# A change to a kernel

A Trainium2 kernel in raw Bass. Each change is traced through the code before it is run; then its result is given, and at the end why.

## The inputs

The reference program's inputs, by name, type and shape:

~~~text
x: float32 [32, 128, 128]
cond_256: float32 [32, 32]
cond_64: float32 [32, 64]
L0_cond_input_basis: float32 [32, 128]
L0_cond_mode_to_rank: float32 [32, 64]
L0_cond_output_basis: float32 [64, 128]
L0_attn_W_q: float32 [128, 128]
L0_attn_W_k: float32 [128, 128]
L0_attn_W_v: float32 [128, 128]
L0_attn_W_o: float32 [128, 128]
L0_attn_gn_weight: float32 [128]
L0_attn_gn_bias: float32 [128]
L0_cond2_rms_w: float32 [128]
L0_cond2_wg_W: float32 [128, 8]
L0_cond2_wg_b: float32 [8]
L0_cond2_gg_W: float32 [32, 8]
L0_cond2_gg_b: float32 [8]
L0_cond2_W1: float32 [8, 128, 256]
L0_cond2_b1: float32 [8, 256]
L0_cond2_W2: float32 [8, 256, 256]
L0_cond2_b2: float32 [8, 256]
L0_cond2_W3: float32 [8, 256, 128]
L0_cond2_b3: float32 [8, 128]
L0_ffn_w_gate: float32 [8, 128]
L0_ffn_W1: float32 [8, 128, 512]
L0_ffn_b1: float32 [8, 512]
L0_ffn_W2: float32 [8, 512, 128]
L0_ffn_b2: float32 [8, 128]
L1_cond_Wqkv: float32 [384, 128]
L1_cond_bqkv: float32 [384]
L1_cond_Wout: float32 [128, 128]
L1_cond_bout: float32 [128]
L1_cond_Wc1: float32 [128, 160]
L1_cond_bc1: float32 [128]
L1_cond_Wc2: float32 [16, 128]
L1_cond_bc2: float32 [16]
L1_cond_We1: float32 [128, 32]
L1_cond_be1: float32 [128]
L1_cond_We2: float32 [128, 128]
L1_cond_be2: float32 [128]
L1_cond_ln_g: float32 [128]
L1_cond_ln_b: float32 [128]
L1_attn_Wq: float32 [128, 1024]
L1_attn_Wk: float32 [128, 1024]
L1_attn_Wv: float32 [128, 1024]
L1_attn_Wb: float32 [128, 8]
L1_attn_Wa: float32 [128, 8]
L1_attn_A_log: float32 [8]
L1_attn_dt_bias: float32 [8]
L1_attn_Wg: float32 [128, 1024]
L1_attn_o_norm_w: float32 [128]
L1_attn_Wo: float32 [1024, 128]
L1_attn_W_fc: float32 [128, 512]
L1_attn_W_proj: float32 [512, 128]
L1_cond2_q_right: float32 [4, 32]
L1_cond2_spectral_gate: float32 [1, 1, 1, 32]
L1_ffn_W_in: float32 [128, 512]
L1_ffn_b_in: float32 [512]
L1_ffn_W_out: float32 [512, 128]
L1_ffn_b_out: float32 [128]
~~~

## The kernel

This version passes the check below. Parts that the changes do not touch are left out, as marked.

~~~python
from contextlib import ExitStack
import concourse.bass as bass
import numpy as np
from concourse import mybir
B = 32
T = 128
D = 128
GB = 4
GROUPS = B // GB
GT = GB * T
NE = 8
HALVES = 2
# ... lines 13 to 19 left out
AX = mybir.AxisListType
class Chain:
    def __init__(self, eng, sem):
        self.eng, self.sem, self.base, self.n = eng, sem, 0, 0
    def turn(self, it, per_turn, before=0):
        self.base, self.n = it * per_turn + before, 0
# ... lines 26 to 36 left out
    def sb(self, name, shape, dt=F32):
        return self.ctx.enter_context(self.nc.sbuf_tensor(f"{self.stage}_{name}", shape, dt))
# ... lines 39 to 56 left out
        last = nc.vector.max(g["t8"][:, b, :], g["p"][:, b, :])
# ... lines 58 to 61 left out
        last = nc.vector.match_replace(g["rest"][:, b, :], g["t8"][:, b, :], g["p"][:, b, :], 0.0)
# ... lines 63 to 73 left out
def mixing_basis(nc, w, c, start_loads):
    K, R = 32, 64
    with ExitStack() as ctx:
        m = Memory(nc, ctx, "basis")
        a = m.sb("a", [R + K, R])
        cols = m.sb("cols", [R + K, R])
# ... lines 80 to 96 left out
        gram, folded, picked, spread, moved, products, sums, gate_rows, gate_bias, roots, chain, done = (
# ... lines 98 to 116 left out
                nc.tensor.matmul(gb_ps[:], w["ones"][0:K, :], gg[:].rearrange("p b e -> p (b e)"), start=True, stop=False)
                nc.tensor.matmul(gb_ps[:], w["ones"][0:1, :], brow[:].rearrange("p b e -> p (b e)"),
                                 start=False, stop=True).then_inc(gate_bias, 1)
                with pe.Fori(0, R // 2 + 1) as turn:
                    pe.wait_ge(picked, turn + 1)
                    nc.tensor.matmul(row_ps[:].rearrange("p c r -> p (c r)"), w["ones"][0:R, 0:R + K],
                                     diag[:].rearrange("p c r -> p (c r)"), start=True, stop=True).then_inc(spread, 1)
                pe.wait_ge(products, 1)
                nc.tensor.matmul(sum_ps[:], w["ones"][0:K, 0:K], prod[:], start=True, stop=True).then_inc(sums, 1)
# ... lines 126 to 173 left out
def retention(nc, w, c, dram):
    NH, HQ = 16, 4
    K, R = 32, 64
    EPS_GN, EPS_RMS = 1e-5, 1e-6
    with ExitStack() as ctx:
        m = Memory(nc, ctx, "ret")
        xT = m.sb("xT", [128, 2, GT])
# ... lines 181 to 185 left out
        kT = m.sb("kT", [128, 2, GT])
# ... lines 187 to 203 left out
        xa = m.ps("xa", [128, GT])
        tb = m.ps("tb", [128, GT])
        x_in = [m.sem(f"x_in{i}") for i in range(2)]
# ... lines 207 to 221 left out
        with nc.Block() as block:
# ... lines 223 to 257 left out
            def _(pe):
# ... lines 259 to 273 left out
                def scores(u, half, b):
                    if b == 0:
                        pe.wait_ge(k_kept, u + 1)
                        pe.wait_ge(qm_made, u + 1)
                    pe.wait_ge(raw_kept, u * GB + b + 1)
                    pe.wait_ge(p_made, (u * GB + b) * HD + HD)
                    for i in range(HQ):
                        rows = slice(i * 32, (i + 1) * 32)
                        nc.tensor.matmul(s_ps[i][:], kT[rows, half, b * T:(b + 1) * T], qm[rows, half, :, b * T:(b + 1) * T],
                                         start=True, stop=True).then_inc(s_made, 1)
# ... lines 284 to 308 left out
                        last = nc.tensor.matmul(tb[:, GB * NE + b:GB * NE + b + 1], sq[:, b * T:(b + 1) * T], w["ones"][:, 0:1],
                                                start=True, stop=True)
# ... lines 311 to 338 left out
            def _(act):
# ... lines 340 to 344 left out
                def keep_v(v, h):
                    act.wait_ge(v_made, v + 1)
                    for b in range(GB):
                        last = nc.scalar.copy(own_heads(vm[:, h, b, :]), xa[:, b * T:(b + 1) * T].rearrange("p (q k d) -> p k q d", q=HQ, k=HQ))
                    last.then_inc(v_kept, 1)
# ... lines 350 to 358 left out
                def norm(u, h):
                    act.wait_ge(affine, u + 1)
                    for b in range(GB):
                        last = nc.scalar.activation(yn[:, b * T:(b + 1) * T], y_ps[h][:, b * T:(b + 1) * T], ACT.Identity,
                                                    bias=shift[:, b:b + 1], scale=scale[:, b:b + 1])
                    last.then_inc(yn_kept, 1)
# ... lines 365 to 501 left out
SLOTS = 256
# ... lines 503 to 506 left out
def routing(nc, w, c, dram, stage):
    with ExitStack() as ctx:
        m = Memory(nc, ctx, f"route{stage}")
        kept = m.sb("kept", [128, NE, B])
# ... lines 511 to 532 left out
        kept_made, counted, marked, added, mapped, turned, rows_kept, chain = (
            m.sem(s) for s in ("kept_made", "counted", "marked", "added", "mapped", "turned", "rows_kept", "chain"))
        x_in = [m.sem(f"x_in{g}") for g in range(GROUPS)]
        stored = [m.sem(f"stored{i}") for i in range(2)]
        with nc.Block() as block:
# ... lines 538 to 549 left out
            def _(pe):
                def turn(g):
                    pe.wait_ge(x_in[g], 16)
                    if g >= 2:
                        pe.wait_ge(rows_kept, g - 1)
                    for b in range(GB):
                        last = nc.tensor.transpose(turn_ps[g % 2][:, b, :], c["x1T"][:, g, b * T:(b + 1) * T], w["ident"][:])
                    last.then_inc(turned, 1)
                pe.wait_ge(kept_made, 1)
                by_pair = kept[:].rearrange("p e b -> p (e b)")
                nc.tensor.matmul(count_ps[:, 0, :], w["ones"][:], by_pair, start=True, stop=True)
# ... lines 561 to 594 left out
                ch.link(nc.vector.tensor_tensor_scan(ends[:], w["ones"][:, 0:NE], tiles[:], 0.0, ALU.mult, ALU.add))
# ... lines 596 to 645 left out
def moe_first(nc, w, c, dram):
    HT, XR, WR = 2, 4, 5
    with ExitStack() as ctx:
# ... lines 649 to 651 left out
        xT = m.sb("xT", [128, 2, SLOTS])
# ... lines 653 to 661 left out
        turned, x_kept, staged, h1_made, h1_kept, h2_made, h2_kept, y_made, y_kept = (
# ... lines 663 to 669 left out
        with nc.Block() as block:
# ... lines 671 to 681 left out
            def _(pe):
                def turn(t):
                    pe.wait_ge(gathered[t % XR], 32 * (t // XR + 1))
                    if t >= 2:
                        pe.wait_ge(x_kept, t - 1)
                    for j in range(2):
                        last = nc.tensor.transpose(xT_ps[t % 2][:, j * 128:(j + 1) * 128], xg[:, t % XR, j * D:(j + 1) * D], w["ident"][:])
                    last.then_inc(turned, 1)
# ... lines 690 to 742 left out
            def _(dve):
# ... lines 744 to 753 left out
                def keep_y(t):
                    if t >= 2:
                        dve.wait_ge(stored[t % 2], 16 * (t // 2))
                    dve.wait_ge(y_made, t + 1)
                    nc.vector.tensor_tensor(y[:, t % 2, :, :], y_ps[t % 2][:, 0:2, :], b3(t).unsqueeze(1).to_broadcast([128, 2, D]),
                                            ALU.add).then_inc(y_kept, 1)
# ... lines 760 to 766 left out
def combine_first(nc, w, c, dram):
    YR = 8
    with ExitStack() as ctx:
# ... lines 770 to 777 left out
        mixed, turned, m_kept, stored, primed, chain = (m.sem(s) for s in ("mixed", "turned", "m_kept", "stored", "primed", "chain"))
        with nc.Block() as block:
# ... lines 780 to 790 left out
            def _(pe):
                def turn(u):
                    pe.wait_ge(mixed, (u + 1) * GB)
                    if u >= 2:
                        pe.wait_ge(m_kept, u - 1)
                    for b in range(GB):
                        last = nc.tensor.transpose(turn_ps[u % 2][:, b * T:(b + 1) * T], rows[:, u * GB + b, :], w["ident"][:])
                    last.then_inc(turned, 1)
# ... lines 799 to 832 left out
def moe_second(nc, w, c, dram):
    HT, XR, WR = 4, 4, 4
    with ExitStack() as ctx:
# ... lines 836 to 838 left out
        xT = m.sb("xT", [128, 2, SLOTS])
# ... lines 840 to 846 left out
        turned, x_kept, staged, h_made, h_kept, y_made, y_kept = (
# ... lines 848 to 853 left out
        with nc.Block() as block:
# ... lines 855 to 865 left out
            def _(pe):
                def turn(t):
                    pe.wait_ge(gathered[t % XR], 32 * (t // XR + 1))
                    if t >= 2:
                        pe.wait_ge(x_kept, t - 1)
                    for j in range(2):
                        last = nc.tensor.transpose(xT_ps[t % 2][:, j * 128:(j + 1) * 128], xg[:, t % XR, j * D:(j + 1) * D], w["ident"][:])
                    last.then_inc(turned, 1)
# ... lines 874 to 906 left out
            def _(dve):
# ... lines 908 to 917 left out
                def keep_y(t):
                    if t >= 2:
                        dve.wait_ge(stored[t % 2], 16 * (t // 2))
                    dve.wait_ge(y_made, t + 1)
                    nc.vector.tensor_tensor(y[:, t % 2, :, :], y_ps[t % 2][:, 0:2, :], b2(t).unsqueeze(1).to_broadcast([128, 2, D]),
                                            ALU.add).then_inc(y_kept, 1)
# ... lines 924 to 930 left out
def combine_second(nc, w, c, dram):
    YR = 8
    with ExitStack() as ctx:
# ... lines 934 to 941 left out
        mixed, turned, x_kept, padded, primed, chain = (m.sem(s) for s in ("mixed", "turned", "x_kept", "padded", "primed", "chain"))
# ... lines 943 to 984 left out
HEAD_DIM = 8
def field_basis(nc, w, c, dram):
    CD = 32
    with ExitStack() as ctx:
# ... lines 989 to 1003 left out
        first, r_kept, fp_made, var, root, normed, turned, turn_kept, logits, peak, exps, fa, stored, chain = (
            m.sem(s) for s in ("first", "r_kept", "fp_made", "var", "root", "normed", "turned", "turn_kept",
                               "logits", "peak", "exps", "fa", "stored", "chain"))
        with nc.Block() as block:
# ... lines 1008 to 1013 left out
            def _(pe):
# ... lines 1015 to 1018 left out
                nc.tensor.matmul(fp_ps[:], w["ones"][0:1, 0:B], w["be2"][:], start=False, stop=True).then_inc(fp_made, 1)
# ... lines 1020 to 1031 left out
            def _(dve):
# ... lines 1033 to 1051 left out
                ch.link(nc.vector.tensor_reduce(mx[:], fa_ps[:], AX.X, ALU.max))
# ... lines 1053 to 1056 left out
def field_attention(nc, w, c, dram):
    NH, HQ, GH = 16, 4, 8
    SCALE = HEAD_DIM ** -0.5
    EPS = 1e-6
    with ExitStack() as ctx:
        m = Memory(nc, ctx, "field")
        xT = m.sb("xT", [128, 2, GT])
        qT = m.sb("qT", [128, 2, GT])
        kT = m.sb("kT", [128, GT])
        km = m.sb("km", [128, 2, HQ, GT])
        v = m.sb("v", [128, GB, D])
        vm = m.sb("vm", [128, 2, GB, HQ * (D + 8)])
# ... lines 1069 to 1074 stand in the diff
        coh = m.sb("coh", [128, 2, GB, NH])
        nm = m.sb("nm", [128, 2, NH])
        zs = m.sb("zs", [128, 2, NH])
        rz = m.sb("rz", [128, 2, NH])
        fe = m.sb("fe", [128, 2, GB, NH, HEAD_DIM])
        p = m.sb("p", [128, 2, NH, T])
# ... lines 1081 to 1086 stand in the diff
        ms = m.sb("ms", [128, GB])
        r = m.sb("r", [128, GB])
# ... lines 1089 to 1101 left out
        xa = m.ps("xa", [128, GT])
        x_in = [m.sem(f"x_in{i}") for i in range(2)]
# ... lines 1104 to 1112 stand in the diff
        with nc.Block() as block:
            @block.sync
            def _(sp):
# ... lines 1116 to 1122 stand in the diff
                for g in range(GROUPS):
                    sp.dma_start(fab[:, g, :], dram["fa"][g * GB:(g + 1) * GB, :].rearrange("(o b) t -> o (b t)", o=1)
                                 .to_broadcast([128, GT])).then_inc(s["fa_in"], 16)
                sp.wait_ge(s["primed"], 1)
                sp.dma_start(dram["aT"][GROUPS + 1, :, :], aT[:]).then_inc(s["a_stored"], 16)
                sp.dma_start(dram["hT"][GROUPS + 1, :, :], hT[:]).then_inc(s["h_stored"], 16)
                with sp.Fori(0, TURNS) as it:
# ... lines 1130 to 1135 stand in the diff
                sp.wait_ge(s["g_kept"], 1)
                sp.dma_start(dram["beta"][1:GROUPS + 2, :, :].rearrange("g p c -> p g c"),
                             beta[:].rearrange("p g b h -> p g (b h)")).then_inc(s["be_stored"], 16)
                sp.wait_ge(s["al_out"], 1)
                sp.dma_start(dram["alpha"][1:GROUPS + 2, :, :].rearrange("g p t -> p g t"), alT[:]).then_inc(s["al_stored"], 16)
                for n in ("a_stored", "h_stored"):
                    sp.wait_ge(s[n], 16 * (GROUPS + 2))
                for n in ("be_stored", "al_stored"):
                    sp.wait_ge(s[n], 16)
                for half in range(2):
                    sp.wait_ge(x_in[half], 16 * (TURNS + 1))
            @block.gpsimd
            def _(pool):
# ... lines 1149 to 1156 stand in the diff
                        nc.gpsimd.tensor_tensor(own_heads(vm[:, h, b, :]), v[:, b, :].rearrange("p (q k d) -> p k q d", q=HQ, k=HQ),
                                                w["ones"][:].rearrange("p (q k d) -> p k q d", q=HQ, k=HQ), ALU.mult).then_inc(s["vm_made"], 1)
                def factor(n, r_slot, h, b, group):
                    pool.wait_ge(s["rz_made"], n + 1)
                    if group is not None:
                        pool.wait_ge(s["coh_kept"], group + 1)
                    wide = lambda ap: ap.unsqueeze(2).to_broadcast([128, NH, HEAD_DIM])
                    nc.gpsimd.tensor_tensor(fe[:, h, b, :, :], wide(rz[:, r_slot, :]), wide(coh[:, h, b, :]), ALU.mult).then_inc(s["fe_made"], 1)
# ... lines 1165 to 1172 stand in the diff
                def root(u):
                    pool.wait_ge(s["ba_kept"], u + 1)
# ... lines 1175 to 1178 left out
                pool.sem_inc(s["fe_made"], FE0)
# ... lines 1180 to 1183 left out
                pool.wait_ge(s["fa_in"], 16 * GROUPS)
                pool.sem_inc(s["vf_made"], 1)
                with pool.Fori(0, TURNS) as it:
                    for half in range(2):
# ... lines 1188 to 1202 stand in the diff
            def _(pe):
# ... lines 1204 to 1210 stand in the diff
                    nc.tensor.matmul(xa[:], w["WkT1"][:], xT[:, h, :], start=True, stop=True).then_inc(s["k_made"], 1)
                def project_v(h):
                    for b in range(GB):
                        last = nc.tensor.matmul(xa[:, b * T:(b + 1) * T], xT[:, h, b * T:(b + 1) * T], w["WvT1"][:], start=True, stop=True)
                    last.then_inc(s["v_made"], 1)
                def project_t(h):
# ... lines 1217 to 1231 stand in the diff
                        nc.tensor.matmul(s_ps[i][:], qT[rows, half, b * T:(b + 1) * T], km[rows, half, :, b * T:(b + 1) * T],
                                         start=True, stop=True).then_inc(s["s_made"], 1)
                def turn(n, slot, i):
                    pe.wait_ge(s["exps"], n * HQ + i + 1 + EXPS0)
                    pe.wait_ge(s["pt_kept"], n * HQ + i - 1 + TURNED0)
                    for k in range(HQ):
                        last = nc.tensor.transpose(pt_ps[i % 2][:, k, :], p[:, slot, i * HQ + k, :], w["ident"][:])
                    last.then_inc(s["turned"], 1)
                def values_before(n, slot, h, b):
                    pe.wait_ge(s["pt_kept"], n * HQ + TURNED0)
# ... lines 1242 to 1247 left out
                def turn_factors(u, h):
                    pe.wait_ge(s["fe_made"], u * GB + 1 + FE0)
                    for b in range(GB):
# ... lines 1251 to 1260 stand in the diff
                    for b in range(GB):
                        nc.tensor.matmul(xa[:, b * 2 * GH:(b + 1) * 2 * GH], aT[:, b * T:(b + 1) * T], w["Wba"][:], start=True, stop=True)
                        last = nc.tensor.matmul(xa[:, MS + b:MS + b + 1], sq[:, b * T:(b + 1) * T], w["mean"][:, 0:1], start=True, stop=True)
                    last.then_inc(s["ms_made"], 1)
                def spread_root(u):
                    pe.wait_ge(s["dg_made"], u + 1)
                    nc.tensor.matmul(xa[:], w["ones"][:], dg[:].rearrange("p b t -> p (b t)"), start=True, stop=True).then_inc(s["rt_made"], 1)
                def alpha_turn():
                    pe.wait_ge(s["al_exp"], 1)
                    for g in range(GROUPS):
                        bank = y_ps if g < GROUPS // 2 else xa
                        at = g % (GROUPS // 2) * T
                        last = nc.tensor.transpose(bank[0:GB * GH, at:at + T], al[:, g, :, :].rearrange("p b h -> p (b h)"), w["ident"][:])
                    last.then_inc(s["al_turned"], 1)
                project_q(0, 0, 16, None)
# ... lines 1276 to 1283 stand in the diff
                with pe.Fori(0, TURNS) as it:
                    for half in range(2):
                        u = it * 2 + half
                        for b in range(GB):
                            n = u * GB + b
                            after = (n + 1, half, b + 1) if b < GB - 1 else (n + 1, 1 - half, 0)
                            turn(n, b % 2, 0)
                            scores(*after, 0, u + 1)
# ... lines 1292 to 1333 stand in the diff
                def keep_q(vv, h):
                    act.wait_ge(s["q_made"], vv + 1)
                    nc.scalar.activation(qT[:, h, :], xa[:], ACT.Identity, bias=c["bqs"][:], scale=SCALE).then_inc(s["q_kept"], 1)
                def keep_k(vv):
                    act.wait_ge(s["k_made"], vv + 1)
                    nc.scalar.activation(kT[:], xa[:], ACT.Identity, bias=w["bk"][:]).then_inc(s["k_kept"], 1)
                def keep_t(vv):
                    act.wait_ge(s["c1_kept"], vv + 1)
                    act.wait_ge(s["t_made"], vv + 1)
                    for b in range(GB):
                        last = nc.scalar.activation(th[:, b * T:(b + 1) * T], xa[:, b * T:(b + 1) * T], ACT.Tanh, bias=c1g[:, b:b + 1])
                    last.then_inc(s["t_kept"], 1)
                def exp_z(u):
                    act.wait_ge(s["z_kept"], u + 1)
# ... lines 1348 to 1355 left out
                def keep_f(u):
                    act.wait_ge(s["f_made"], u + 1)
                    nc.scalar.copy(fT[:], xa[:]).then_inc(s["f_kept"], 1)
                def keep_a(u):
                    act.wait_ge(s["o_made"], u + 1)
                    act.wait_ge(s["a_stored"], u * 16 + 16)
                    nc.scalar.activation(aT[:], xa[:], ACT.Identity, bias=w["bout"][:]).then_inc(s["a_kept"], 1)
# ... lines 1363 to 1369 left out
                    act.wait_ge(s["g_kept"], 1)
                    nc.scalar.activation(al[:], pos[:], ACT.Exp, scale=-1.0).then_inc(s["al_exp"], 1)
# ... lines 1372 to 1378 stand in the diff
                        u = it * 2 + half
                        for b in range(GB):
# ... lines 1381 to 1398 stand in the diff
                alpha_ln()
                alpha_last()
            @block.vector
            def _(dve):
                ch = Chain(dve, s["chain"])
                def keep_v(vv):
                    dve.wait_ge(s["v_made"], vv + 1)
                    nc.vector.tensor_tensor(v[:], xa[:].rearrange("p (b f) -> p b f", f=D),
# ... lines 1407 to 1417 stand in the diff
                    ch.link(nc.vector.tensor_scalar(coh[:, h, :, :], coh[:, h, :, :], 1.0, 1.0 / (1.0 - FIELD), ALU.add, ALU.mult))
                    nc.vector.reciprocal(coh[:, h, :, :], coh[:, h, :, :]).then_inc(s["coh_kept"], 1)
                def peaks(n, slot, i):
                    dve.wait_ge(s["s_made"], n * HQ + i + 1)
                    nc.vector.tensor_reduce(nm[:, slot, i * HQ:(i + 1) * HQ], s_ps[i][:], AX.X, ALU.max, negate=True).then_inc(s["peak"], 1)
                def norm_before(n, slot):
                    dve.wait_ge(s["exps"], n * HQ + EXPS0)
                    dve.wait_ge(s["fe_made"], n - 1 + FE0)
                    nc.vector.reciprocal(rz[:, slot, :], zs[:, slot, :]).then_inc(s["rz_made"], 1)
                def keep_turned(n, slot, i):
                    dve.wait_ge(s["turned"], n * HQ + i + 1)
                    nc.vector.tensor_copy(pT[:, slot, i * HQ:(i + 1) * HQ, :], pt_ps[i % 2][:]).then_inc(s["pt_kept"], 1)
                def keep_y(u):
                    dve.wait_ge(s["y_made"], u + 1)
                    dve.wait_ge(s["f_kept"], u + 1)
                    nc.vector.tensor_tensor(yT[:], y_ps[:], fT[:], ALU.mult).then_inc(s["y_kept"], 1)
                def keep_alpha(u):
                    dve.wait_ge(s["ms_made"], u + 1)
                    nc.vector.tensor_copy(raw[:], xa[:, 0:MS].rearrange("p (b h) -> p b h", h=2 * GH))
                    nc.vector.tensor_scalar(ms[:], xa[:, MS:MS + GB], EPS, None, ALU.add).then_inc(s["ba_kept"], 1)
# ... lines 1438 to 1443 left out
                def norm(u):
                    dve.wait_ge(s["rt_made"], u + 1)
                    dve.wait_ge(s["h_stored"], u * 16 + 16)
                    nc.vector.tensor_tensor(hT[:], xa[:], aT[:], ALU.mult).then_inc(s["h_kept"], 1)
# ... lines 1448 to 1463 left out
                def alpha_out():
                    dve.wait_ge(s["al_turned"], 1)
                    for k, bank in enumerate((y_ps, xa)):
                        gs = slice(k * GROUPS // 2, (k + 1) * GROUPS // 2)
# ... lines 1468 to 1470 left out
                for t in (pT, vm, fe, coh, vf, aT, hT, beta):
                    nc.vector.memset(t[:], 0.0)
                nc.vector.memset(zs[:], 1.0)
                nc.vector.memset(y_ps[:], 0.0)
# ... lines 1475 to 1480 stand in the diff
                before = ch.n
                LINKS = 2
                with dve.Fori(0, TURNS) as it:
                    ch.turn(it, 2 * LINKS, before)
                    for half in range(2):
                        u = it * 2 + half
                        for b in range(GB):
# ... lines 1488 to 1517 stand in the diff
                keep_y(GROUPS)
                keep_alpha(GROUPS)
                scale_alpha(GROUPS)
                norm(GROUPS)
# ... lines 1522 to 1525 left out
def delta_rule(nc, w, dram):
# ... lines 1527 to 1532 left out
    def pieces(wave):
        return [(pair, wave - pair + 1) for pair in range(PAIRS) if 1 <= wave - pair + 1 < NB]
    SOLVED = [sum(len(pieces(v)) for v in range(wave)) for wave in range(WAVES + 1)]
    with ExitStack() as ctx:
# ... lines 1537 to 1597 left out
        with nc.Block() as block:
            @block.sync
            def _(sp):
                def load_tokens(buf, src, r, sem):
                    sp.dma_start(buf[:, r.half, :], dram[src][r.group_v if buf is hv else r.group, :, r.b * T:(r.b + 1) * T].squeeze(0)).then_inc(sem[r.half], 16)
# ... lines 1603 to 1610 left out
                def load_lanes(p, before):
# ... lines 1612 to 1615 left out
                    sp.dma_start(ll[:].rearrange("p j i -> p (j i)"),
                                 dram["lanes"][p.pair, :, :, :, :].rearrange("g h j i -> (g h) (j i)")).then_inc(s["ll_in"], 16)
                def move_inverses(p):
# ... lines 1619 to 1622 left out
                    for g in range(NB):
                        sp.dma_start(di[g * BL:(g + 1) * BL, p.pair, :, g * BL:(g + 1) * BL],
                                     dram["inverses"][p.pair, g, :, :, :].rearrange("h i j -> i h j")).then_inc(inv_in[p.pair], 16)
                def store_x(r):
                    sp.wait_ge(s["x_kept"], r.n + 2)
                    sp.dma_start(dram["xpT"][r.group, :, r.b * T:(r.b + 1) * T].squeeze(0), xo[:, r.half, :]).then_inc(x_stored[r.half], 16)
# ... lines 1629 to 1675 left out
            def _(pe):
# ... lines 1677 to 1723 left out
                def project_v(r, i):
                    if i == 0:
                        pe.wait_ge(hv_in[r.half], r.two * 16 + 16)
                    pe.wait_ge(s["og_kept"], r.n * 2 + i + 1)
                    nc.tensor.matmul(z_ps[i][:].rearrange("p h t -> p (h t)"), hv[:, r.half, :], w["dWv"][:, i * GT:(i + 1) * GT],
                                     start=True, stop=True).then_inc(s["v_made"], 1)
# ... lines 1730 to 1817 left out
            def _(act):
# ... lines 1819 to 1830 left out
                def keep_v(r):
                    for i in range(2):
                        act.wait_ge(s["v_made"], r.n * 2 + i + 1)
                        nc.scalar.activation(sv[:, heads[i], :], z_ps[i][:], ACT.Silu).then_inc(s["v_kept"], 1)
# ... lines 1835 to 1895 left out
                    ch.link(nc.gpsimd.tensor_tensor(dd[:].rearrange("p i j -> p (i j)")[:, 0:BL * BL:BL + 1], w["ones"][:, 0:BL], w["ones"][:, 0:BL], ALU.mult))
# ... lines 1897 to 1955 left out
                        nc.vector.tensor_tensor(sv[rows, two, :], sv[rows, two, :], z_ps[2 * pair // HH][rows, at, :], ALU.subtract).then_inc(s["z_kept"], 1)
# ... lines 1957 to 2009 left out
def last_layer(nc, w, dram):
# ... lines 2011 to 2015 left out
    with ExitStack() as ctx:
# ... lines 2017 to 2051 left out
        x_in = [m.sem(f"x_in{i}") for i in range(2)]
# ... lines 2053 to 2079 left out
        with nc.Block() as block:
            @block.sync
            def _(sp):
                def load(g):
# ... lines 2084 to 2131 left out
                    nc.tensor.matmul(s_ps[:, 128:129], w["ones"][0:1, :], one[:], start=True, stop=True).then_inc(s["one_spread"], 1)
# ... lines 2133 to 2188 left out
                act.sem_inc(s["h_kept"], 2)
# ... lines 2190 to 2192 left out
            def _(pool):
# ... lines 2194 to 2199 left out
                pool.sem_inc(s["f2_high"], 1)
# ... lines 2201 to 2212 left out
            def _(dve):
# ... lines 2214 to 2232 left out
                def integers(i, name):
                    wide = wsc[:, i, :].unsqueeze(2).to_broadcast([128, HT, D])
# ... lines 2235 to 2256 left out
                def residual(g):
                    dve.wait_ge(s["x3b_kept"], g.n + 1)
                    dve.wait_ge(s["y_made"], g.n + 1)
                    nc.vector.tensor_tensor(x3[:, g.half, :], y_ps[:], r2[:, g.half, :], ALU.mult).then_inc(s["y_kept"], 1)
                    dve.wait_ge(s["y_kept"], g.n + 2)
# ... lines 2262 to 2268 left out
                def scale(k):
# ... lines 2270 to 2276 left out
                    nc.vector.tensor_reduce(one[:], s_ps[0:1, 0:128], AX.X, ALU.max).then_inc(s["one_made"], 1)
# ... lines 2278 to 2282 left out
                def hidden_peak(g):
                    dve.wait_ge(s["h_kept"], g.n + 3)
                    nc.vector.tensor_reduce(am[:, g.of(1)], hid[:, g.of(HT * GT)], AX.X, ALU.max, apply_absolute_value=True).then_inc(s["am_made"], 1)
# ... lines 2286 to 2288 left out
                def output(g):
                    dve.wait_ge(out_stored[g.half], g.stores)
                    dve.wait_ge(s["o_made"], g.n + 1)
# ... lines 2292 to 2296 left out
                for n in ("f2_low", "r2_kept", "y_kept", "xr_kept", "x3_kept", "x3_kept"):
                    dve.sem_inc(s[n], 1)
# ... lines 2299 to 2309 left out
SHARED = {"ident": (128, 128), "ones": (128, 128), "mean": (128, 128)}
HEADS = {"inquarter": (128, 4), "condT": (32, 32)}
# ... lines 2312 to 2315 left out
           "tokid": (128, B), "steps": (128, 16)}
ROUTED = {"cw": ((128, NE, B), F32), "token": ((128, COLUMNS), U32), "place": ((128, 2, B), U32),
# ... lines 2318 to 2324 stand in the diff
LAST = {"Wfc": (128, 512), "Wproj": (128, 4, 128), "qleft_all": (128, 32), "qright": (128, 4), "qleft": (128, 4),
        "right_sign": (128, 4), "left_sign": (128, 4), "sgate": (128, 1), "same": (128, 128), "WinT": (128, 4, 128),
        "Wout2": (128, 4, 128), "bin": (128, 4), "bout2": (128, 1)}
BASIS = ("raw", "OBT", "WqkvT", "ones", "wg1", "rms_w", "wgb", "ggb", "condT", "ggW", "ident")
KEPT = {"wg1": (128, 8), "obw": (64, 384), "gball": (128, GB + B, 8), "mtr": (32, 64), "c1b": (128, 2 * GB + B), "expA": (128, 8), "bqs": (128, 1)}
INPUTS = {"xT": (GROUPS + 2, 128, GT), **SHARED, **HEADS, **MIXING, **EXPERTS, **FIELDS, **DELTA, **LAST}
def program(nc, I, outT):
    dram = {"xT": I["xT"], "outT": outT}
# ... lines 2333 to 2390 left out
def laid_out(i):
    f = np.float32
    turned = lambda z: np.ascontiguousarray(z.T)
    column = lambda z: z[:, None]
# ... lines 2395 to 2400 left out
    xT = i["x"].reshape(GROUPS, GT, D).transpose(0, 2, 1)
# ... lines 2402 to 2413 left out
    a["inquarter"] = (head[:, None] % 4 == np.arange(4)[None]).astype(f)
# ... lines 2415 to 2425 left out
    Wc1, Wqkv, bqkv = i["L1_cond_Wc1"], i["L1_cond_Wqkv"], i["L1_cond_bqkv"]
    a["Wc1xT"], a["Wc1cT"] = turned(Wc1[:, :D]), turned(Wc1[:, D:])
    a["We1T"], a["We2T"], a["Wc2T"], a["WoutT"] = (turned(i["L1_cond_" + k]) for k in ("We1", "We2", "Wc2", "Wout"))
    a["be2"], a["be1"], a["bc1"] = i["L1_cond_be2"][None], column(i["L1_cond_be1"]), column(i["L1_cond_bc1"])
    a["lng"], a["lnb"] = rows(i["L1_cond_ln_g"], B), rows(i["L1_cond_ln_b"], B)
    inv = f(10000.0) ** np.repeat(np.arange(0, D, 2, dtype=f) / f(D), 2)
# ... lines 2432 to 2437 stand in the diff
    for k in "qkvg":
        a["dW" + k] = i["L1_attn_W" + k]
    a["dWo"], a["onw"] = tiles(i["L1_attn_Wo"], 8), column(i["L1_attn_o_norm_w"])
# ... lines 2441 to 2455 left out
    a["bin"], a["bout2"] = turned(i["L1_ffn_b_in"].reshape(4, 128)), column(i["L1_ffn_b_out"])
# ... lines 2457 to 2468 left out
~~~

## The check

Each version is built for the chip and then run in the instruction-level simulator with its race detector on. The run must end, and the outputs must be finite and agree with the reference within bounds. A version can fail by a data race, a semaphore race, a deadlock, NaN or inf, wrong values, a read of memory that it has not written, or a refusal by the build. The simulator fills memory that was never written with NaN and refuses most reads of bytes that still belong to an earlier tile.

## Change 1, to the kernel above

~~~diff
--- before.py
+++ after.py
@@ -1069,6 +1069,7 @@
         th = m.sb("th", [128, GT])
         c1g = m.sb("c1g", [128, GB])
         zc = m.sb("zc", [128, GB, NH])
+        xsum = m.sb("xsum", [128, GB])
         vsum = m.sb("vsum", [128, GB])
         fab = m.sb("fab", [128, GROUPS, GT])
         vf = m.sb("vf", [128, GT])
@@ -1081,6 +1082,7 @@
         pT = m.sb("pT", [128, 2, NH, T])
         fT = m.sb("fT", [128, GT])
         yT = m.sb("yT", [128, GT])
+        yv = m.sb("yv", [128, GT])
         aT = m.sb("aT", [128, GT])
         sq = m.sb("sq", [128, GT])
         half_power = m.sb("half_power", [128, GB])
@@ -1104,9 +1106,9 @@
         names = ("primed q_made q_kept k_made k_kept km_made v_made v_kept vm_made c1_kept t_made t_kept z_made z_kept z_exp coh_kept "
                  "s_made peak exps rz_made fe_made f_made f_kept turned pt_kept y_made y_kept o_made a_kept sq_kept ms_made "
                  "ba_kept r_made dg_made rt_made h_kept scaled z_sized ba_exp one_kept ln_kept g_kept al_exp al_turned al_out "
-                 "fa_in vf_made a_stored h_stored be_stored al_stored chain rooting").split()
+                 "fa_in vf_made yv_made xsum_kept a_stored h_stored be_stored al_stored chain rooting").split()
         s = {n: m.sem(n) for n in names}
-        EXPS0, TURNED0, FE0 = HQ, 2, 2
+        EXPS0, TURNED0, FE0, H0 = HQ, 2, 2, 1
         VSUM, MS = GB * NH, GB * 2 * GH
         def own_heads(rows):
             return rows.rearrange("p (k x) -> p k x", k=HQ)[:, :, 0:D].rearrange("p k (q y) -> p k q y", q=HQ)[:, :, :, 0:8]
@@ -1116,7 +1118,7 @@
                 def store_before(u, slot):
                     sp.wait_ge(s["a_kept"], u + 1)
                     sp.dma_start(dram["aT"][slot, :, :].squeeze(0), aT[:]).then_inc(s["a_stored"], 16)
-                    sp.wait_ge(s["h_kept"], u + 1)
+                    sp.wait_ge(s["h_kept"], u + 1 + H0)
                     sp.dma_start(dram["hT"][slot, :, :].squeeze(0), hT[:]).then_inc(s["h_stored"], 16)
                 for half in range(2):
                     sp.dma_start(xT[:, half, :], dram["x2T"][1 + half, :, :]).then_inc(x_in[half], 16)
@@ -1130,6 +1132,7 @@
                     for half in range(2):
                         u = it * 2 + half
                         sp.wait_ge(s["t_made"], u + 1)
+                        sp.wait_ge(s["xsum_kept"], u + 1)
                         sp.dma_start(xT[:, half, :], dram["x2T"][bass.ds(u + 3, 1), :, :].squeeze(0)).then_inc(x_in[half], 16)
                         store_before(u, bass.ds(u, 1))
                 store_before(GROUPS, bass.ds(GROUPS, 1))
@@ -1149,8 +1152,10 @@
                 ch = Chain(pool, s["rooting"])
                 def mask_k(count, h):
                     pool.wait_ge(s["k_kept"], count)
-                    nc.gpsimd.tensor_tensor(km[:, h, :, :], kT[:].unsqueeze(1).to_broadcast([128, HQ, GT]),
-                                            w["inquarter"][:].unsqueeze(2).to_broadcast([128, HQ, GT]), ALU.mult).then_inc(s["km_made"], 1)
+                    for cols in (slice(0, T), slice(T, GT)):
+                        wide = [128, HQ, cols.stop - cols.start]
+                        nc.gpsimd.tensor_tensor(km[:, h, :, cols], kT[:, cols].unsqueeze(1).to_broadcast(wide),
+                                                w["inquarter"][:].unsqueeze(2).to_broadcast(wide), ALU.mult).then_inc(s["km_made"], 1)
                 def spread_v(count, h):
                     pool.wait_ge(s["v_kept"], count)
                     for b in range(GB):
@@ -1165,8 +1170,13 @@
                 def square(u):
                     pool.wait_ge(s["a_kept"], u + 1)
                     nc.gpsimd.tensor_tensor(sq[:], aT[:], aT[:], ALU.mult).then_inc(s["sq_kept"], 1)
+                def add_field(u):
+                    pool.wait_ge(s["y_kept"], u + 1)
+                    pool.wait_ge(s["vf_made"], u + 1)
+                    nc.gpsimd.tensor_tensor(yv[:], yT[:], vf[:], ALU.add).then_inc(s["yv_made"], 1)
                 def field(u, group):
                     pool.wait_ge(s["z_kept"], u + 1)
+                    pool.wait_ge(s["yv_made"], u + 1)
                     by_batch = lambda ap: ap.rearrange("p (b t) -> p b t", t=T)
                     nc.gpsimd.tensor_tensor(by_batch(vf[:]), by_batch(fab[:, group, :].squeeze(1)), vsum[:].unsqueeze(2).to_broadcast([128, GB, T]),
                                             ALU.mult).then_inc(s["vf_made"], 1)
@@ -1188,15 +1198,17 @@
                         u = it * 2 + half
                         n = u * GB
                         factor(n, 1, 1 - half, GB - 1, None)
+                        add_field(u)
                         factor(n + 1, 0, half, 0, u)
+                        field(u, bass.ds(u, 1))
+                        factor(n + 2, 1, half, 1, None)
                         mask_k(u + 2, 1 - half)
                         square(u)
-                        field(u, bass.ds(u, 1))
-                        factor(n + 2, 1, half, 1, None)
+                        factor(n + 3, 0, half, 2, None)
                         root(u)
-                        factor(n + 3, 0, half, 2, None)
                         spread_v(u + 2, 1 - half)
                 factor(B, 1, 1, GB - 1, None)
+                add_field(GROUPS)
                 square(GROUPS)
                 root(GROUPS)
             @block.tensor
@@ -1204,7 +1216,7 @@
                 def project_q(vv, h, load, kept):
                     pe.wait_ge(x_in[h], load)
                     if kept is not None:
-                        pe.wait_ge(s["f_kept"], kept)
+                        pe.wait_ge(s["z_kept"], kept)
                     nc.tensor.matmul(xa[:], w["WqT1"][:], xT[:, h, :], start=True, stop=True).then_inc(s["q_made"], 1)
                 def project_k(vv, h):
                     pe.wait_ge(s["q_kept"], vv + 1)
@@ -1217,15 +1229,15 @@
                     nc.tensor.matmul(xa[:], w["Wc1xT"][:], xT[:, h, :], start=True, stop=True).then_inc(s["t_made"], 1)
                 def coherence_and_sums(u):
                     pe.wait_ge(s["t_kept"], u + 1)
-                    pe.wait_ge(s["v_kept"], u + 1)
+                    pe.wait_ge(s["xsum_kept"], u + 1)
                     for b in range(GB):
                         nc.tensor.matmul(xa[:, b * NH:(b + 1) * NH], th[:, b * T:(b + 1) * T], w["Wc2T"][:], start=True, stop=True)
-                        last = nc.tensor.matmul(xa[:, VSUM + b:VSUM + b + 1], v[:, b, :], w["ones"][:, 0:1], start=True, stop=True)
-                    last.then_inc(s["z_made"], 1)
+                    nc.tensor.matmul(xa[:, VSUM:VSUM + GB], w["WvT1"][:], xsum[:], start=True, stop=True).then_inc(s["z_made"], 1)
                 def scores(n, half, b, pair, group):
                     if b == 0 and pair == 0:
                         pe.wait_ge(s["q_kept"], group + 1)
-                        pe.wait_ge(s["km_made"], group + 1)
+                    if b < 2 and pair == 0:
+                        pe.wait_ge(s["km_made"], group * 2 + 1 + b)
                     pe.wait_ge(s["exps"], n * HQ + 2 * pair + 2 + EXPS0 - HQ)
                     for i in (2 * pair, 2 * pair + 1):
                         rows = slice(i * 32, (i + 1) * 32)
@@ -1251,10 +1263,8 @@
                         last = nc.tensor.transpose(xa[:, b * T:(b + 1) * T], fe[:, h, b, :, :].rearrange("p h d -> p (h d)"), w["ident"][:])
                     last.then_inc(s["f_made"], 1)
                 def output(u):
-                    pe.wait_ge(s["y_kept"], u + 1)
-                    pe.wait_ge(s["vf_made"], u + 1)
-                    nc.tensor.matmul(xa[:], w["WoutT"][:], yT[:], start=True, stop=False)
-                    nc.tensor.matmul(xa[:], w["WoutT"][:], vf[:], start=False, stop=True).then_inc(s["o_made"], 1)
+                    pe.wait_ge(s["yv_made"], u + 1)
+                    nc.tensor.matmul(xa[:], w["WoutT"][:], yv[:], start=True, stop=True).then_inc(s["o_made"], 1)
                 def alpha_beta(u):
                     pe.wait_ge(s["a_kept"], u + 1)
                     pe.wait_ge(s["sq_kept"], u + 1)
@@ -1276,8 +1286,6 @@
                 project_k(0, 0)
                 pe.wait_ge(s["k_kept"], 1)
                 project_v(0)
-                pe.wait_ge(s["v_kept"], 1)
-                project_t(0)
                 scores(0, 0, 0, 0, 0)
                 scores(0, 0, 0, 1, 0)
                 pe.wait_ge(s["primed"], 1)
@@ -1292,42 +1300,48 @@
                             if b == 1:
                                 pe.wait_ge(s["y_kept"], u + 1)
                                 pe.wait_ge(s["vm_made"], (u + 1) * GB)
+                            if b == 0:
+                                pe.wait_ge(s["v_kept"], u + 1)
+                                pe.wait_ge(s["h_kept"], u + H0)
+                                project_t(half)
+                            if b == 1:
+                                pe.wait_ge(s["f_kept"], u + 1)
+                                coherence_and_sums(u)
+                                pe.wait_ge(s["y_kept"], u + 1)
+                                pe.wait_ge(s["vm_made"], (u + 1) * GB)
                             values_before(n, (b + 1) % 2, half if b else 1 - half, (b - 1) % GB)
-                            if b == 0:
-                                coherence_and_sums(u)
-                            if b == 1:
+                            if b == 2:
                                 project_k(u + 1, 1 - half)
                             if b == 3:
+                                pe.wait_ge(s["a_kept"], u + 1)
+                                project_v(1 - half)
+                            turn(n, b % 2, 1)
+                            if b == 3:
                                 pe.wait_ge(s["v_kept"], u + 2)
-                                spread_root(u)
-                            turn(n, b % 2, 1)
-                            if b == 0:
-                                pe.wait_ge(s["z_kept"], u + 1)
-                                turn_factors(u, 1 - half)
-                            if b == 2:
                                 alpha_beta(u)
-                            if b == 3:
-                                pe.wait_ge(s["h_kept"], u + 1)
-                                project_t(1 - half)
                             turn(n, b % 2, 2)
                             scores(*after, 1, u + 1)
                             turn(n, b % 2, 3)
                             if b == 0:
+                                pe.wait_ge(s["t_kept"], u + 1)
+                                turn_factors(u, 1 - half)
+                            if b == 1:
                                 project_q(u + 1, 1 - half, it * 16 + 16 + 16 * half, u + 1)
-                            if b == 1:
+                            if b == 2:
                                 pe.wait_ge(s["k_kept"], u + 2)
                                 output(u)
-                            if b == 2:
+                            if b == 3:
                                 pe.wait_ge(s["ba_kept"], u + 1)
-                                project_v(1 - half)
+                                spread_root(u)
                 values_before(B, 1, 1, GB - 1)
-                pe.wait_ge(s["t_kept"], GROUPS + 1)
+                pe.wait_ge(s["h_kept"], GROUPS + H0)
                 turn_factors(GROUPS, 1)
+                pe.wait_ge(s["f_kept"], GROUPS + 1)
                 output(GROUPS)
                 alpha_beta(GROUPS)
                 pe.wait_ge(s["ba_kept"], GROUPS + 1)
                 spread_root(GROUPS)
-                pe.wait_ge(s["h_kept"], GROUPS + 1)
+                pe.wait_ge(s["h_kept"], GROUPS + 1 + H0)
                 alpha_turn()
             @block.scalar
             def _(act):
@@ -1372,7 +1386,6 @@
                 act.sem_inc(s["exps"], EXPS0)
                 keep_q(0, 0)
                 keep_k(0)
-                keep_t(0)
                 act.wait_ge(s["primed"], 1)
                 with act.Fori(0, TURNS) as it:
                     for half in range(2):
@@ -1381,18 +1394,18 @@
                             n = u * GB + b
                             for i in range(HQ):
                                 exp_scores(n, b % 2, i)
-                                if b == 0 and i == 2:
+                                if b == 0 and i == 3:
+                                    keep_t(u)
+                                if b == 1 and i == 1:
                                     keep_f(u)
-                                if b == 0 and i == 3:
+                                if b == 1 and i == 3:
                                     exp_z(u)
-                                if b == 1 and i == 0:
+                                if b == 2 and i == 1:
                                     keep_q(u + 1, 1 - half)
-                                if b == 1 and i == 2:
+                                if b == 2 and i == 3:
                                     keep_k(u + 1)
-                                if b == 2 and i == 0:
+                                if b == 3 and i == 1:
                                     keep_a(u)
-                                if b == 3 and i == 3:
-                                    keep_t(u + 1)
                 keep_f(GROUPS)
                 keep_a(GROUPS)
                 alpha_exp()
@@ -1407,11 +1420,15 @@
                                             w["bvb"][:].unsqueeze(1).to_broadcast([128, GB, D]), ALU.add).then_inc(s["v_kept"], 1)
                 def keep_c1(vv):
                     nc.vector.tensor_scalar(c1g[:], c["c1b"][:, bass.ds(vv * GB + GB, GB)], 0.0, None, ALU.add).then_inc(s["c1_kept"], 1)
+                def sum_x(u, h, load):
+                    dve.wait_ge(x_in[h], load)
+                    nc.vector.tensor_reduce(xsum[:], xT[:, h, :].rearrange("p (b t) -> p b t", t=T), AX.X, ALU.add).then_inc(s["xsum_kept"], 1)
                 def keep_z(u):
                     dve.wait_ge(s["z_made"], u + 1)
                     nc.vector.tensor_tensor(zc[:], xa[:, 0:GB * NH].rearrange("p (b h) -> p b h", h=NH),
                                             w["bc2b"][:].unsqueeze(1).to_broadcast([128, GB, NH]), ALU.add)
-                    nc.vector.tensor_copy(vsum[:], xa[:, VSUM:VSUM + GB]).then_inc(s["z_kept"], 1)
+                    nc.vector.scalar_tensor_tensor(vsum[:], w["bvc"][:].to_broadcast([128, GB]), float(T), xa[:, VSUM:VSUM + GB],
+                                                   ALU.mult, ALU.add).then_inc(s["z_kept"], 1)
                 def coherence(u, h):
                     dve.wait_ge(s["z_exp"], u + 1)
                     ch.link(nc.vector.tensor_scalar(coh[:, h, :, :], zc[:], 1.0, 1e-8, ALU.add, ALU.mult))
@@ -1475,6 +1492,7 @@
                 nc.vector.memset(alT[:], 0.0).then_inc(s["primed"], 1)
                 dve.wait_ge(s["primed"], 1)
                 dve.sem_inc(s["pt_kept"], TURNED0)
+                dve.sem_inc(s["h_kept"], H0)
                 keep_v(0)
                 for i in range(HQ):
                     peaks(0, 0, i)
@@ -1488,30 +1506,30 @@
                             n = u * GB + b
                             now, then = b % 2, (b + 1) % 2
                             norm_before(n, then)
-                            if b == 1:
+                            if b == 2:
                                 coherence(u, half)
                             keep_turned(n, now, 0)
                             for i in range(2):
                                 peaks(n + 1, then, i)
                             if b == 0:
+                                sum_x(u, half, it * 16 + 16)
+                            if b == 1:
+                                keep_y(u)
                                 keep_z(u)
                             if b == 3:
-                                norm(u)
+                                dve.wait_ge(s["vm_made"], (u + 1) * GB)
+                                keep_v(u + 1)
                             keep_turned(n, now, 1)
-                            if b == 2:
+                            keep_turned(n, now, 2)
+                            if b == 3:
                                 keep_alpha(u)
-                            keep_turned(n, now, 2)
                             for i in range(2, HQ):
                                 peaks(n + 1, then, i)
                             keep_turned(n, now, 3)
-                            if b == 0:
-                                keep_y(u)
-                            if b == 1:
+                            if b == 3:
                                 keep_c1(u + 1)
-                            if b == 2:
-                                dve.wait_ge(s["vm_made"], (u + 1) * GB)
-                                keep_v(u + 1)
                                 scale_alpha(u)
+                                norm(u)
                 assert ch.n == 2 * LINKS, ch.n
                 ch.turn(0, 0, before + GROUPS * LINKS)
                 norm_before(B, 1)
@@ -2318,7 +2336,7 @@
           "weight": ((128, 2, B), F32), "owner": ((1, TILES), I32)}
 FIELDS = {"Wc1cT": (32, 128), "Wc1xT": (128, 128), "We1T": (32, 128), "We2T": (128, 128), "be2": (1, 128), "be1": (128, 1),
           "bc1": (128, 1), "lng": (32, 128), "lnb": (32, 128), "peT": (128, 128), "Alog": (128, 8), "WqT1": (128, 128),
-          "WkT1": (128, 128), "WvT1": (128, 128), "bq": (128, 1), "bk": (128, 1), "bvb": (128, 128), "Wc2T": (128, 16),
+          "WkT1": (128, 128), "WvT1": (128, 128), "bq": (128, 1), "bk": (128, 1), "bvb": (128, 128), "bvc": (128, 1), "Wc2T": (128, 16),
           "bc2b": (128, 16), "WoutT": (128, 128), "bout": (128, 1), "eps6": (128, 1), "Wba": (128, 16), "dtb": (128, 8)}
 DELTA = {"dWq": (128, 1024), "dWk": (128, 1024), "dWv": (128, 1024), "dWg": (128, 1024), "dWo": (128, 8, 128),
          "onw": (128, 1), "offblock": (128, 128), "headrow": (128, 2, 32), "headpick": (128, 8)}
@@ -2432,6 +2450,7 @@
     a["peT"] = turned(np.sin((pos.astype(f)[:, None] / inv[None]).astype(f)).astype(f))
     a["WqT1"], a["WkT1"], a["WvT1"] = (turned(Wqkv[k * D:(k + 1) * D]) for k in range(3))
     a["bq"], a["bk"], a["bvb"] = column(bqkv[:D]), column(bqkv[D:2 * D]), rows(bqkv[2 * D:])
+    a["bvc"] = column(bqkv[2 * D:])
     a["bc2b"], a["bout"] = rows(i["L1_cond_bc2"]), column(i["L1_cond_bout"])
     a["eps6"], a["Alog"], a["dtb"] = np.full((128, 1), 1e-6, f), rows(i["L1_attn_A_log"]), rows(i["L1_attn_dt_bias"])
     a["Wba"] = np.concatenate([i["L1_attn_Wb"], i["L1_attn_Wa"]], 1)
~~~

### Trace

1. The diff, hunk by hunk.
- New SBUF: `xsum` [128, 4], `yv` [128, 512]. New semaphores: `yv_made`, `xsum_kept`. New constant: `H0 = 1`.
- SP: the `h_kept` thresholds rise by `H0`; the reload of `xT[:, half, :]` also waits for `xsum_kept`.
- Pool: `mask_k` becomes two instructions (columns 0:128 and 128:512), each incrementing `km_made`. `add_field` writes `yv` from `yT` and `vf`; `field` waits for `yv_made`; the loop order changes.
- PE: `project_q` waits for `z_kept`. The sums come from `WvT1` and `xsum`. `scores` waits on `km_made` at `b < 2` with value `group * 2 + 1 + b`. `output` is one matmul on `yv`. The users of bank `xa` are reordered and the prologue `project_t(0)` goes.
- ACT: `keep_t`, `keep_f`, `exp_z`, `keep_q`, `keep_k` and `keep_a` move; the prologue `keep_t(0)` goes.
- DVE: `sum_x` is new, `vsum` gains the bias `bvc`, `h_kept` is primed by `H0`, and `coherence`, `keep_y`, `keep_z`, `keep_v`, `keep_alpha`, `keep_c1`, `scale_alpha` and `norm` move.
- Host: input `bvc` is declared (128, 1) and filled with `column(bqkv[2 * D:])`.

2. Arithmetic of the sums. The old sum over tokens of v, bias included, is Wv·(sum of x) + T·bv. The new matmul has stationary `WvT1` [128, 128] and moving `xsum` [128, 4], output [128, 4] at `VSUM = 64`, inside one 2 KiB bank. `scalar_tensor_tensor` computes `bvc * 128 + xa`. Only one of its tensor inputs is in PSUM, as the Trainium skill's PSUM page requires of VectorE. `xsum` reduces each group of 128 columns of `xT`, in batch order. The values agree.

3. Output. WoutT applied to yT plus WoutT applied to vf equals WoutT applied to their sum. `yv` is all SBUF on Pool, which is legal. `field(u)` overwrites `vf` only after `yv_made >= u + 1`. The next `add_field(u + 1)` overwrites `yv`, and it waits for `y_kept >= u + 2`. That lies behind PE work issued after `output(u)`, and TensorE matmuls complete in program order. This closes.

4. Order on `xa`. In group u the users are `project_t`, `turn_factors` (after `t_kept`), `coherence_and_sums` (after `f_kept`), `project_q` (after `z_kept`), `project_k` (after `q_kept`), `output` (after `k_kept >= u + 2`), `project_v` (after `a_kept`), `alpha_beta` (after `v_kept >= u + 2`), `spread_root` (after `ba_kept`). The next `project_t` waits for `h_kept >= u + 1 + H0`. With u = 0 the first `project_t` waits for `h_kept >= 1`, given by `dve.sem_inc(s["h_kept"], H0)`. Each writer of the bank waits for the last reader.

5. Does the doubled wait at `b == 1` lock? PE waits for `y_kept >= u + 1` before `coherence_and_sums`. DVE at `b == 1` runs `keep_y(u)` before `keep_z(u)`. `keep_y` needs `f_kept >= u + 1`, which ACT gives at `b == 1, i == 1` from the `f_made` of PE's `b == 0`. Nothing there needs `z_made`, so the repeated pair is only redundant.

6. The `km_made` counts. `mask_k(count, h)` now gives 2 increments a call. Group g's first call is complete at 2g + 2, its first half at 2g + 1. In `scores`, the new lines are `if b < 2 and pair == 0: pe.wait_ge(s["km_made"], group * 2 + 1 + b)`. For the prologue call `scores(0, 0, 0, 0, 0)` the value is 1, satisfied by the first half of group 0's mask.

7. Which `group` do the loop calls pass? The call is the unchanged line `scores(*after, 0, u + 1)`, with `after = (n + 1, half, b + 1) if b < GB - 1 else (n + 1, 1 - half, 0)`. The argument `u + 1` is the true group only at loop `b == 3`, where `after` has b = 0. Before the change `group` was read only under `b == 0 and pair == 0`, so the mismatch at other b was harmless. Now callee b = 1 reads it too.

8. First trip by hand: u = 0, half = 0, loop b = 0, n = 0. `after = (1, 0, 1)`, so the call is `scores(1, 0, 1, 0, 1)`. It does not enter the `b == 0` branch. It enters `b < 2`, and waits for `km_made >= 1 * 2 + 1 + 1 = 4`. The data it reads, `km[rows, 0, :, 128:256]`, belongs to group 0 and is ready at count 2. The wait therefore asks for both halves of group 1's mask.

9. Can `km_made` reach 4 at that point? Group 1's mask is Pool's `mask_k(u + 2, 1 - half)`, at u = 0 `mask_k(2, 1)`, which waits for `k_kept >= 2`. `keep_k(0)` gave 1. The second increment is `keep_k(u + 1)` on ACT at b = 2, i = 3, and it waits for `k_made >= 2`. The second `k_made` comes from `project_k(u + 1, 1 - half)`, which PE issues at loop b = 2. PE is still at loop b = 0, in the wait of step 8. The circle is PE wait on `km_made`, Pool wait on `k_kept`, ACT wait on `k_made`, PE.

10. Could the left-out Pool prologue (lines 1180 to 1183) supply the missing counts? It is unchanged by the diff. The passing code waited `km_made >= group + 1` and paired `mask_k(u + 2, ...)` with group u + 1, which fits a single prologue mask for group 0 and no offset. An offset would have let scores of a new group pass before its mask. The prologue projects k only once, so group 1's mask cannot be made there. After the change the prologue gives 2, and 4 is not reached.

11. Do the other engines find a way round? DVE at n = 0 does `keep_turned(0, 0, 0)` and then `peaks(1, 1, 0)`, which needs `s_made >= 5`. The four prologue scores give 4, and the fifth is the stuck matmul. ACT finishes the four `exp_scores` of n = 0 and then waits in `keep_t(0)` for `t_made`, which `project_t` gives only later on PE. Pool stops at `add_field(0)`, waiting for `y_kept >= 1`, even before `mask_k(2, 1)`. All four stand still, and SP waits for `t_made >= 1`.

12. Pool order otherwise: `norm_before(n)` needs factors up to n - 2. `factor(n + 1)` needs `coh_kept`, made by DVE at b = 2 and needed by DVE at b = 3. `factor(n + 3)` after `mask_k` and `square` is needed by PE's `turn_factors` at the next b = 0, and by DVE only at the next b = 1. No further cycle shows there.

13. Weighing. The arithmetic, the bank order and the new buffers close. The wait in step 8 uses the next group's number for a batch of the present group, and cannot be met on any schedule, in the first trip of the field attention loop. No race is met before it in the printed lines. The forecast is a deadlock.

Verdict before the run: it deadlocks (chance of passing: 3 in 100).

### Result

The version deadlocked.

~~~text
DeadlockException: Deadlock detected!
simulate(): machine quiescent with 10 timeline(s) still parked — deadlock:
  Core 0: PE waits for PL, PL waits for DVE, DVE waits for PE.
  The program has branches, so an instruction said to be still to come may never run.
  Core 0: PE is stuck at I-17656 (FusedRegOps, just before kernel.py:1244): field_km_made (Sem113) is 2 and must be >= 4. PL I-8555 (TensorTensor, kernel.py:1157) would add 1, but comes 11 instructions after I-8532, where PL is stuck; 3 more instructions would add to it.
  Core 0: PL is stuck at I-8532 (EventSemaphore, just before kernel.py:1176): field_y_kept (Sem134) is 0 and must be >= 1. DVE I-9826 (TensorTensor, kernel.py:1450) would add 1, but comes 23 instructions after I-9776, where DVE is stuck; 2 more instructions would add to it.
  Core 0: DVE is stuck at I-9776 (TensorReduce, kernel.py:1439): field_s_made (Sem124) is 4 and must be >= 5. PE I-8687 (Matmult, kernel.py:1244) would add 1, but comes 1 instruction after I-17656, where PE is stuck; 31 more instructions would add to it.
  Core 0: ACT is stuck at I-
~~~

## Trying a fix

Step 8 found it: PE's `field_km_made (Sem113) is 2 and must be >= 4` is `scores(1, 0, 1, 0, 1)`, where `group` already names the next group. At b = 1 the needed count is `(group - 1) * 2 + 2`, hence `group * 2 + 1 - b`.

~~~diff
--- before.py
+++ after.py
@@ -1238,5 +1238,5 @@
                         pe.wait_ge(s["q_kept"], group + 1)
                     if b < 2 and pair == 0:
-                        pe.wait_ge(s["km_made"], group * 2 + 1 + b)
+                        pe.wait_ge(s["km_made"], group * 2 + 1 - b)
                     pe.wait_ge(s["exps"], n * HQ + 2 * pair + 2 + EXPS0 - HQ)
                     for i in (2 * pair, 2 * pair + 1):
~~~

The first trip now asks for 2, which `km_made` already holds, and the b = 0 calls still ask for the first half at `group * 2 + 1`. At b = 1 both halves of the present group are awaited, which covers b = 2 and 3 and keeps `kT` safe before the next `project_k`. Space and totals stay the same. The reordered `xa` chain never ran past this wait, so a hidden fault remains the main risk. Chance of passing: 88 in 100.

The patched version passed the check.

The run confirms that the wait was the fault and that no second one lay behind it in the simulator; the patched version was not run on a chip. The patch cures the fault and gives up no part of the change: the first-half wait at b = 0 stays. Where the loop's calls pass b = 1, 2 or 3, `group` still names the next group; the helper now corrects this at b = 1 and does not read `group` at 2 and 3. The loop call `scores(*after, 0, u + 1)` is another place to mend.

## Why change 1 failed

The rule comes from the code: a wait must ask for a count that covers the data it guards and that can be reached without anything that comes after the wait. The passing kernel had the same argument in its calls, protected by the guard `if b == 0 and pair == 0:`, under which it was the true group. A chip would hang too; the Trainium skill's page on debugging hangs lists unsatisfiable semaphore waits as a cause.

The trace in hindsight. Steps 7 and 8 decided it: the unchanged argument and the count asked for.

The circle in step 9 is one of real dependencies, and it shows that the count cannot come; it is not a list of the places where the engines park. The reported ring runs through Pool at `y_kept` and DVE at `s_made`, where step 11 already places them.

Step 10 rested on the left-out Pool prologue; the printed value 2 settles it. The place of ACT in step 11 stays likely, since the message breaks off and the body of `exp_scores` is left out. The run of the patched version supports the closings in steps 2 to 5 and 12 as far as the simulator goes.

To carry over. When a helper's guard is widened so that an argument is read in more cases, recompute that argument at every unchanged call, and compare the awaited count with what the producers can give without anything that comes after the wait.
